# A change to a kernel

A Trainium2 kernel in raw Bass. Each change is traced through the code before it is run; then its result is given, and at the end why.

## The kernel

This version passes the check below. Parts that the changes do not touch are left out, as marked.

~~~python
import concourse.bass as bass
from concourse import mybir
from contextlib import ExitStack
def attention_layers(nc, x, ctx_nat, ctx_tr, self_mask, ctx_mask, front, dec, out):
    f32, i32 = mybir.dt.float32, mybir.dt.int32
    ALU, ACT, AX = mybir.AluOpType, mybir.ActivationFunctionType, mybir.AxisListType
    ds = bass.ds
    B, S, E = x.shape
    _, S2, C = ctx_nat.shape
    L, _, HDIM = dec["sa_q"].shape
    P = 128
    EK = E // P
    D = 64
    H = HDIM // D
    HC = HDIM // P
# ... lines 16 to 21 stand in the diff
    G = 4
    GB = H // G
    SG = NB * GB
    NH = NB * H
    V2 = HDIM // 512
# ... lines 27 to 35 stand in the diff
    FF_OUT = Q_END + FC // 2
    SA_LAG, CA_LAG = 3, 4
    SUM_LAG = 2
    PROBS, RAWS = 8, 3
    KEY_STEPS = {(1 if c < HC // 2 else NH - HC // 2) + c: c for c in range(HC)}
    EARLY = SA_LAG
    SUM_Q = SG + 2
    SUM_CA = SUM_Q + HC
    MAIN = {"proj0": FF_OUT - 1, "proj1": FF_OUT + 1, "score0": (SG + NH) // 2, "score1": (SG + NH) // 2,
# ... lines 45 to 47 left out
    BETWEEN = {"proj0": 1 + V2 + HC, "proj1": V2 + HC, "stats": 1, "tn": NB, "dve": 1 + 2 * EARLY, "pool": 1}
    FRONT_LOOP, START, MAIN_LOOP = range(3)
    class Place:
        def __init__(self, part, it=0):
            self.part, self.it, self.n = part, it, {}
        def base(self, name):
# ... lines 54 to 61 stand in the diff
            return self.base(name) + k + 1
        def next(self, name):
            self.n[name] = self.n.get(name, 0) + 1
            return self.n[name] - 1
        def check(self):
            want = (FRONT, BETWEEN, MAIN)[self.part]
            for name, n in self.n.items():
                assert n == want[name], (name, n, want[name])
    scope = ExitStack()
    with scope:
        def sb(name, shape, dt=f32):
            return scope.enter_context(nc.sbuf_tensor(name, shape, dt))
        def sem(name):
            return scope.enter_context(nc.semaphore(name))
        ident = sb("ident", [P, P])
        eps = sb("eps", [S, 2, NB])
        minus_half = sb("minus_half", [S, NB])
# ... lines 79 to 85 stand in the diff
        c_q = sb("c_q", [P, EK, HDIM])
        c_kT = sb("c_kT", [P, HC, C])
        c_v = sb("c_v", [P, H, 2, D])
        c_o = sb("c_o", [P, HC, E])
        f_1 = sb("f_1", [P, EK, FC * P])
        f_2 = sb("f_2", [P, FC, E])
        f_b1 = sb("f_b1", [P, FC])
        norm = sb("norm", [P, 2, EK])
        pre = sb("pre", [P, 2, EK])
        o_bias = sb("o_bias", [S, 3, E])
# ... lines 96 to 104 stand in the diff
        q_diag = k_diag
        v_all = sb("v", [P, NB * HDIM])
        v = v_all[0:S, :].rearrange("p (b n) -> p b n", b=NB)
        oT = sb("oT", [P, HC, T2])
# ... lines 109 to 112 left out
        raw = sb("raw", [S, RAWS, S2])
        prob = sb("prob", [KR, PROBS, G * S])
        probT = sb("probT", [KR, 2, KJ, G * S])
        negmax = sb("negmax", [P, G * SG + NH])
        total = sb("total", [P, G * SG + NH])
# ... lines 118 to 124 stand in the diff
        fw = [q_flat[:, 0:FW], q_flat[:, FW:2 * FW], oT[:, :, :].rearrange("p c t -> p (c t)")[:, 0:FW]]
        fwq = [a[:, 0:EK * E].rearrange("p (k n) -> p k n", k=EK) for a in fw]
# ... lines 127 to 136 stand in the diff
                 for n in ("proj0", "proj1", "score0", "score1", "tr0", "tr1", "sum0", "sum1")}
        ready = {n: sem(f"{n}_ready") for n in banks}
        taken = {n: sem(f"{n}_taken") for n in banks if "score" not in n}
        setup_ids = sem("setup_ids")
        setup_done = sem("setup_done")
        front_loaded = sem("front_loaded")
        x_loaded = sem("x_loaded")
        ctx_loaded = sem("ctx_loaded")
# ... lines 145 to 148 left out
        front_done = sem("front_done")
# ... lines 150 to 152 left out
        pool_step = sem("pool_step")
        passed = sem("passed")
        stats_ready = sem("stats_ready")
        rstd_ready = sem("rstd_ready")
        tn_ready = sem("tn_ready")
        resid_ready = sem("resid_ready")
        negmax_ready = sem("negmax_ready")
        exp_ready = sem("exp_ready")
        rtotal_ready = sem("rtotal_ready")
        prob_ready = sem("prob_ready")
        stored = sem("stored")
        SMALL = 6
        FRONT_DMAS = 3 * 6 + 2 + 1 + 5 + 2
        block = scope.enter_context(nc.Block())
        @block.sync
# ... lines 168 to 178 stand in the diff
            def load_pair_cmask(p):
                sp.dma_start(cmask[:, :, :], ctx_mask[ds(p * NB, NB)].partition_broadcast(P)).then_inc(cmask_loaded, 16)
            def chunks(a, l):
                return a[ds(l, 1)].rearrange("o (k p) n -> p (o k) n", p=P)
# ... lines 183 to 194 left out
            def load_ff(l):
                sp.dma_start(f_1[:, :, :], chunks(dec["ff_w1"], l)).then_inc(loaded["f_1"], 16)
                sp.dma_start(f_2[:, :, :], chunks(dec["ff_w2"], l)).then_inc(loaded["f_2"], 16)
            def load_small(l):
                sp.dma_start(f_b1[:, :], dec["ff_b1"][ds(l, 1)].rearrange("o p k -> p (o k)")).then_inc(loaded["small"], 16)
                for n, name in enumerate(("pre_g", "pre_b")):
                    sp.dma_start(pre[:, n, :], dec[name][ds(l, 1)].rearrange("o p k -> p (o k)"))\
# ... lines 202 to 208 stand in the diff
                for j, name in enumerate(("bq", "bk", "bv")):
# ... lines 210 to 216 stand in the diff
            for n, a in enumerate((front[0]["bo"], front[2]["bo"], front[1]["bv_row"], front[1]["gamma"], front[1]["beta"])):
                sp.dma_start(fbias[:, n, :], spread(a, KR)).then_inc(front_loaded, 16)
            for n, name in enumerate(("norm_g", "norm_b")):
                sp.dma_start(norm[:, n, :], dec[name]).then_inc(front_loaded, 16)
            load_qkv(0)
# ... lines 222 to 237 stand in the diff
                sp.wait_ge(cmask_used, at.it + 1)
                load_pair_cmask(p)
                sp.wait_ge(ready["proj1"], at.at("proj1", CA_OUT + 1))
                load_pair_ctx(p)
            def layer(l, last):
# ... lines 243 to 245 left out
                sp.wait_ge(ready["proj1"], at.at("proj1", Q_END))
                if last:
                    sp.wait_ge(smask_used, L * PAIRS)
# ... lines 249 to 268 left out
        def _(pool):
            pool.memset(ident[:, :], 0.0).then_inc(setup_ids, 1)
# ... lines 271 to 274 left out
            pool.memset(cbias[:, :, :], 0.0)
            pool.memset(c_v[:, :, :, :], 0.0)
            pool.memset(k_diag[:, :, :, :], 0.0).then_inc(setup_ids, 1)
            pool.wait_ge(setup_ids, 2)
            pool.affine_select(out=ident[:, :], in_=ident[:, :], compare_op=ALU.not_equal, fill=1.0, base=0,
# ... lines 280 to 302 stand in the diff
                pool.tensor_tensor(pr, pr, rtotal[0:S, G * g:G * g + G].unsqueeze(2).broadcast_to([S, G, S]), ALU.mult)\
                    .then_inc(prob_ready, 1)
            inverse_std(Place(START), 0)
            for g in range(EARLY - 1):
                normalise_group(Place(MAIN_LOOP), g)
            with pool.Fori(0, L) as l:
                with pool.Fori(0, PAIRS) as p:
                    at = Place(MAIN_LOOP, l * PAIRS + p)
                    pool.wait_ge(loaded["small"], (l + 1) * (16 * SMALL))
                    pool.wait_ge(taken["proj1"], at.emptied("proj1", 0))
                    pool.tensor_tensor(tw[:, :, :], t_all[:, ds(p * NB, NB), :],
                                       o_bias[:, 0, :].unsqueeze(1).broadcast_to([S, NB, E]), ALU.add).then_inc(resid_ready, 1)
# ... lines 315 to 331 left out
        def _(pe):
            def fill(at, name):
                if name in taken:
                    pe.wait_ge(taken[name], at.emptied(name, at.next(name)))
                return banks[name]
            def done(ins, name):
                ins.then_inc(ready[name], 1)
            def transposes_of(at, a, name="proj0"):
                bank = fill(at, name)
                for k in range(EK):
                    for b in range(NB):
                        ins = pe.transpose(bank[:, k * T2 + b * S:k * T2 + (b + 1) * S], a[:, b, k * P:(k + 1) * P],
                                           ident[0:S, 0:S])
                done(ins, name)
            def project(at, name, weights, moving):
                bank = fill(at, name)
                for k, (w, m) in enumerate(zip(weights, moving)):
                    ins = pe.matmul(bank[0:w.shape[1], 0:m.shape[1]], w, m, start=k == 0, stop=k == len(weights) - 1)
                done(ins, name)
            def out_rows(at, stationary, weights, written=False, slots=("proj1",), between=None):
                counts = dict(at.n)
                for b in range(NB):
                    if between and b == 1:
                        between()
                    if b < len(slots):
                        bank, col = fill(at, slots[b]), 0
                    else:
                        col = b * E
                    terms = [(a[:, b * S:(b + 1) * S], w) for a, w in zip(stationary, weights)]
                    for k, (a, w) in enumerate(terms):
                        if written and b == 0:
                            name, fills = f"proj{k % 2}", len(terms) // 2
                            pe.wait_ge(taken[name], at.emptied(name, counts[name] - fills + k // 2 + 1))
                        ins = pe.matmul(bank[0:S, col:col + E], a, w, start=k == 0, stop=k == len(terms) - 1)
                    if b >= NB - len(slots):
# ... lines 367 to 439 stand in the diff
                pe.wait_ge(tn_ready, at.at("tn", NB * (n + 1)))
                transposes_of(at, tn, name)
            def projected(at, name, w, m, c):
                project(at, name, [w[:, k, c * P:(c + 1) * P] for k in range(EK)], [m[:, k, :] for k in range(EK)])
# ... lines 444 to 446 left out
            def emptied(at, *names):
                for name in names:
                    pe.wait_ge(taken[name], at.emptied(name, at.n[name]))
# ... lines 450 to 587 left out
        def _(act):
            def filled(at, name):
                act.wait_ge(ready[name], at.at(name, at.next(name) + 1))
                return banks[name]
            def copy(o, i):
                return act.activation(o, i, ACT.Copy)
            def plus(o, i, bias):
                return act.activation(o, i, ACT.Identity, bias=bias)
            def softmax_row(at, k, o, i, scale, col):
                act.wait_ge(negmax_ready, at.at("negmax", k + 1))
                act.activation(o, i, ACT.Exp, bias=negmax[0:S, col:col + 1], scale=scale,
# ... lines 599 to 635 stand in the diff
                    ins = act.activation(o[:, k, :], bank[:, k * T2:(k + 1) * T2], ACT.Identity,
                                         scale=scale_bias[:, 0, k:k + 1], bias=scale_bias[:, 1, k:k + 1])
                ins.then_inc(taken[name], 1)
            def self_exponentials(at, t):
                act.wait_ge(ready[f"tr{t % 2}"], at.at(f"tr{t % 2}", t // 2 - PROBS // 2 + 1))
                act.wait_ge(negmax_ready, at.at("negmax", t + 1))
                bank = banks[f"score{t % 2}"]
                for h in range(G):
                    col = G * t + h
# ... lines 645 to 729 left out
        def _(dve):
            def filled(at, name):
                dve.wait_ge(ready[name], at.at(name, at.next(name) + 1))
                return banks[name]
            def gate(s, value):
                dve.wait_ge(s, value)
                dve.sem_inc(passed, 1)
            def link(at, ins):
                ins.then_inc(dve_step, 1)
                linked(at)
            def linked(at):
# ... lines 741 to 828 stand in the diff
                for b in range(NB):
                    normalise(tn[:, b, :], a, b).then_inc(tn_ready, 1)
            def diagonal(at, name, o, c):
                bank = filled(at, name)
# ... lines 833 to 835 left out
            def chunk(at, o, n):
                bank = filled(at, "proj1")
                dve.tensor_copy(o, bank[0:o.shape[0], 0:n]).then_inc(taken["proj1"], 1)
# ... lines 839 to 913 left out
                            dve.tensor_copy(probT[0:S, 1, 0, :], bank[0:S, 0:G * S]).then_inc(taken["tr1"], 1)
# ... lines 915 to 1012 left out
~~~

## The check

Each version is built for the chip and then run in the instruction-level simulator with its race detector on. The run must end, and the outputs must be finite and agree with the reference within bounds. A version can fail by a data race, a semaphore race, a deadlock, NaN or inf, wrong values, a read of memory that it has not written, or a refusal by the build. The simulator fills memory that was never written with NaN and refuses most reads of bytes that still belong to an earlier tile.

## Change 1, to the kernel above

~~~diff
--- before.py
+++ after.py
@@ -16,6 +16,7 @@
     FC = dec["ff_w1"].shape[2] // P
     NB = 2
     PAIRS = B // NB
+    assert B % (2 * NB) == 0
     T2 = NB * S
     KJ = 3
     KR = S2 // KJ
@@ -27,9 +28,11 @@
     FRONT_SCALE = float(E) ** -0.5
     SCALE = float(D) ** -0.5
     MASKED = -1.0e9 / SCALE
-    FRONT = {"proj0": 14, "proj1": 14, "score0": 3, "score1": 3, "tr0": 2, "tr1": 2, "sum0": 3, "sum1": 3,
-             "stats": 1, "tn": 1, "resid": 2, "negmax": 3 * NB, "exp": 3 * NB, "prob": 3 * NB, "rtotal": 0,
-             "dve": 4 * NB + 3, "pool": 1}
+    NU = 2
+    ROUNDS = PAIRS // NU
+    FRONT = {"proj0": 14 * NU, "proj1": 14 * NU, "score0": 3 * NU, "score1": 3 * NU, "tr0": 2 * NU, "tr1": 2 * NU,
+             "sum0": 3 * NU, "sum1": 3 * NU, "stats": NU, "tn": NU, "resid": 2 * NU, "negmax": 3 * NB * NU,
+             "exp": 3 * NB * NU, "prob": 3 * NB * NU, "rtotal": 0, "dve": (4 * NB + 3) * NU, "pool": NU}
     SA_OUT = 0
     CA_OUT = 1 + V2 + 3 * HC // 2
     Q_END = CA_OUT + 1 + HC // 2
@@ -54,8 +57,8 @@
             if self.part == FRONT_LOOP:
                 return self.it * FRONT[name]
             if self.part == START:
-                return PAIRS * FRONT[name]
-            return PAIRS * FRONT[name] + BETWEEN.get(name, 0) + self.it * MAIN[name]
+                return ROUNDS * FRONT[name]
+            return ROUNDS * FRONT[name] + BETWEEN.get(name, 0) + self.it * MAIN[name]
         def at(self, name, k):
             return self.base(name) + k
         def emptied(self, name, k):
@@ -79,7 +82,8 @@
         masked = sb("masked", [S, 1])
         t_all = sb("t_all", [S, B, E])
         ctxT = sb("ctxT", [P, B * S2])
-        ctxN = sb("ctxN", [KR, NB, KJ, C])
+        ctxN2 = sb("ctxN", [KR, NU, NB, KJ, C])
+        ctxN = ctxN2[:, 0]
         w_q = sb("w_q", [P, EK, HDIM])
         w_kv = sb("w_kv", [P, EK, 2 * HDIM])
         w_o = sb("w_o", [P, HC, E])
@@ -96,9 +100,11 @@
         tw = sb("tw", [S, NB, E])
         tn = sb("tn", [S, NB, E])
         stats = sb("stats", [S, NB, 6])
-        mv = sb("mv", [S, NB, 2])
-        veps = sb("veps", [S, NB])
-        rstd = sb("rstd", [S, NB])
+        mv2 = sb("mv", [S, NU, NB, 2])
+        mv = mv2[:, 0]
+        veps = sb("veps", [S, NU, NB])
+        rstd2 = sb("rstd", [S, NU, NB])
+        rstd = rstd2[:, 0]
         tnT = sb("tnT", [P, EK, T2])
         tnT_next = sb("tnT_next", [P, EK, T2])
         k_diag = sb("k_diag", [P, HC, 2, T2])
@@ -118,7 +124,8 @@
         rtotal = sb("rtotal", [P, G * SG + NH])
         smask = sb("smask", [S, NB, S], i32)
         smask0 = sb("smask0", [S, NB, S], i32)
-        cmask = sb("cmask", [P, NB, S2], i32)
+        cmask2 = sb("cmask", [P, NU, NB, S2], i32)
+        cmask = cmask2[:, 0]
         cbias = sb("cbias", [S, NB, S2])
         FW = 2 * EK * E + 2 * E
         q_flat = qcT[:, :, :].rearrange("p h t -> p (h t)")
@@ -127,10 +134,16 @@
         fwo = [a[:, EK * E:2 * EK * E].rearrange("p (k n) -> p k n", k=EK) for a in fw]
         fwk = [a[:, 2 * EK * E:2 * EK * E + E] for a in fw]
         fwv = [a[:, 2 * EK * E + E:FW] for a in fw]
-        fkT = v_all[:, 0:NB * EK * S2].rearrange("p (b k n) -> p b k n", b=NB, k=EK)
-        fqT = v_all[:, NB * EK * S2:NB * EK * S2 + EK * T2].rearrange("p (k n) -> p k n", k=EK)
-        fcT = sb("fcT", [P, T2])
-        faT = tnT_next
+        one = f_1[:, :, :].rearrange("p k n -> p (k n)")
+        two = f_2[:, :, :].rearrange("p k n -> p (k n)")
+        k_end, q_end = NB * EK * S2, NB * EK * S2 + EK * T2
+        fkT = [a[:, 0:k_end].rearrange("p (b k n) -> p b k n", b=NB, k=EK) for a in (v_all, two)]
+        fqT = [a.rearrange("p (k n) -> p k n", k=EK) for a in (v_all[:, k_end:q_end], one[:, 0:EK * T2])]
+        ftnT = [tnT, one[:, EK * T2:2 * EK * T2].rearrange("p (k n) -> p k n", k=EK)]
+        faT = [tnT_next, one[:, 2 * EK * T2:3 * EK * T2].rearrange("p (k n) -> p k n", k=EK)]
+        fcT = [sb("fcT", [P, T2]), one[:, 3 * EK * T2:3 * EK * T2 + T2]]
+        ftw = [tw, two[0:S, k_end:k_end + NB * E].rearrange("p (b e) -> p b e", b=NB)]
+        fraw = [raw[:, 0], raw[:, 1], raw[:, 2], one[0:S, 3 * EK * T2 + T2:3 * EK * T2 + T2 + S2]]
         fcol = sb("fcol", [P, 3, 3, EK])
         fbias = prob[:, PROBS - 3:PROBS, :].rearrange("p a n -> p (a n)")[:, 0:5 * E].rearrange("p (a n) -> p a n", a=5)
         banks = {n: scope.enter_context(nc.psum_tensor(n, [P, 512], f32))
@@ -168,11 +181,11 @@
         def _(sp):
             def spread(a, rows):
                 return a.partition_broadcast(rows)
-            def load_pair_x(p):
-                sp.dma_start(tw[:, :, :], x[ds(p * NB, NB)].rearrange("b s e -> s b e")).then_inc(x_loaded, 16)
-                sp.dma_start(cmask[:, :, :], ctx_mask[ds(p * NB, NB)].partition_broadcast(P)).then_inc(x_loaded, 16)
-            def load_pair_ctx(p):
-                sp.dma_start(ctxN[:, :, :, :], ctx_nat[ds(p * NB, NB)].rearrange("b (j r) c -> r b j c", r=KR))\
+            def load_pair_x(p, u):
+                sp.dma_start(ftw[u][:, :, :], x[ds(p * NB, NB)].rearrange("b s e -> s b e")).then_inc(x_loaded, 16)
+                sp.dma_start(cmask2[:, u], ctx_mask[ds(p * NB, NB)].partition_broadcast(P)).then_inc(x_loaded, 16)
+            def load_pair_ctx(p, u=0):
+                sp.dma_start(ctxN2[:, u], ctx_nat[ds(p * NB, NB)].rearrange("b (j r) c -> r b j c", r=KR))\
                     .then_inc(ctx_loaded, 16)
             def load_pair_smask(p):
                 sp.dma_start(smask[:, :, :], self_mask[ds(p * NB, NB)].rearrange("b q k -> q b k")).then_inc(smask_loaded, 16)
@@ -202,7 +215,8 @@
                         .then_inc(loaded["small"], 16)
                 for n, name in enumerate(("sa_ob", "ca_ob", "ff_b2")):
                     sp.dma_start(o_bias[:, n, :], dec[name][ds(l, 1)].partition_broadcast(S)).then_inc(loaded["small"], 16)
-            load_pair_x(0)
+            for u in range(NU):
+                load_pair_x(u, u)
             for n in range(3):
                 sp.dma_start(fwq[n], front[n]["Wq"].rearrange("(k p) n -> p k n", p=P)).then_inc(front_loaded, 16)
                 sp.dma_start(fwk[n], front[n]["Wk"]).then_inc(front_loaded, 16)
@@ -210,7 +224,8 @@
                     sp.dma_start(fcol[:, n, j, :], front[n][name]).then_inc(front_loaded, 16)
                 if n == 0:
                     sp.dma_start(ctxT[:, :], ctx_tr).then_inc(front_loaded, 16)
-                    load_pair_ctx(0)
+                    for u in range(NU):
+                        load_pair_ctx(u, u)
                 sp.dma_start(fwv[n], front[n]["Wv"]).then_inc(front_loaded, 16)
                 if n != 1:
                     sp.dma_start(fwo[n], front[n]["Wo"].rearrange("(k p) n -> p k n", p=P)).then_inc(front_loaded, 16)
@@ -222,16 +237,17 @@
             load_w_o(0)
             sp.wait_ge(setup_done, 1)
             load_ca(0)
-            load_ff(0)
             load_small(0)
-            with sp.Fori(1, PAIRS) as p:
-                sp.wait_ge(front_done, p)
-                load_pair_x(p)
-                load_pair_ctx(p)
+            with sp.Fori(1, ROUNDS) as i:
+                for u in range(NU):
+                    sp.wait_ge(front_done, (i - 1) * NU + u + 1)
+                    load_pair_x(i * NU + u, u)
+                    load_pair_ctx(i * NU + u, u)
             sp.wait_ge(front_done, PAIRS)
             load_pair_ctx(0)
             load_pair_smask(0)
             load_pair_cmask(0)
+            load_ff(0)
             def next_pair(at, p):
                 sp.wait_ge(smask_used, at.it + 1)
                 load_pair_smask(p)
@@ -280,23 +296,26 @@
                                pattern=[[-1, P]], channel_multiplier=1).then_inc(setup_done, 1)
             for name in taken:
                 pool.sem_inc(taken[name], 1)
-            def inverse_std(at, which):
+            def inverse_std(at, which, u=0):
                 k = at.next("stats")
                 pool.wait_ge(stats_ready, at.at("stats", k + 1))
-                pool.tensor_tensor(veps[:, :], mv[:, :, 1], eps[:, which, :], ALU.add).then_inc(pool_step, 1)
+                pool.tensor_tensor(veps[:, u], mv2[:, u, :, 1], eps[:, which, :], ALU.add).then_inc(pool_step, 1)
                 pool.wait_ge(pool_step, at.at("pool", at.next("pool") + 1))
-                pool.tensor_tensor(rstd[:, :], veps[:, :], minus_half[:, :], ALU.pow).then_inc(rstd_ready, 1)
-            def add_bias(bias):
+                pool.tensor_tensor(rstd2[:, u], veps[:, u], minus_half[:, :], ALU.pow).then_inc(rstd_ready, 1)
+            def add_bias(bias, tw=tw):
                 pool.tensor_tensor(tw[:, :, :], tw[:, :, :], bias.unsqueeze(1).broadcast_to([S, NB, E]), ALU.add)\
                     .then_inc(resid_ready, 1)
             pool.wait_ge(front_loaded, 16 * FRONT_DMAS)
-            with pool.Fori(0, PAIRS) as p:
-                at = Place(FRONT_LOOP, p)
-                pool.wait_ge(ready["proj0"], at.at("proj0", 1))
-                add_bias(fbias[0:S, 0, :])
-                inverse_std(at, 1)
-                pool.wait_ge(ready["proj0"], at.at("proj0", 10))
-                add_bias(fbias[0:S, 1, :])
+            with pool.Fori(0, ROUNDS) as i:
+                at = Place(FRONT_LOOP, i)
+                for u in range(NU):
+                    pool.wait_ge(ready["proj0"], at.at("proj0", u + 1))
+                    add_bias(fbias[0:S, 0, :], ftw[u])
+                for u in range(NU):
+                    inverse_std(at, 1, u)
+                for u in range(NU):
+                    pool.wait_ge(ready["proj0"], at.at("proj0", 9 * NU + u + 1))
+                    add_bias(fbias[0:S, 1, :], ftw[u])
             def normalise_group(at, g):
                 pr = prob[0:S, g % PROBS, :].rearrange("p (h k) -> p h k", h=G)
                 pool.wait_ge(rtotal_ready, at.at("rtotal", g + 1))
@@ -367,73 +386,94 @@
                         done(ins, slots[b - NB + len(slots)])
             pe.wait_ge(setup_done, 1)
             pe.wait_ge(front_loaded, 16 * FRONT_DMAS)
-            with pe.Fori(0, PAIRS) as p:
-                at = Place(FRONT_LOOP, p)
-                pe.wait_ge(x_loaded, (p + 1) * 32)
-                pe.wait_ge(ctx_loaded, (p + 1) * 16)
+            with pe.Fori(0, ROUNDS) as i:
+                at = Place(FRONT_LOOP, i)
+                pe.wait_ge(x_loaded, (i + 1) * (32 * NU))
+                pe.wait_ge(ctx_loaded, (i + 1) * (16 * NU))
                 for n in range(3):
-                    if n == 1:
-                        pe.wait_ge(taken["proj1"], at.emptied("proj1", at.n["proj1"]))
-                    if n == 2:
-                        pe.wait_ge(tn_ready, p + 1)
-                    transposes_of(at, tw)
+                    before = at.n.get("proj1", 0)
+                    for u in range(NU):
+                        if n == 1:
+                            pe.wait_ge(taken["proj1"], at.emptied("proj1", before - NU + u + 1))
+                        if n == 2:
+                            pe.wait_ge(tn_ready, at.at("tn", u + 1))
+                        transposes_of(at, ftw[u])
                     pe.wait_ge(taken["proj0"], at.emptied("proj0", at.n["proj0"]))
-                    for e in range(EK):
-                        project(at, f"proj{e}", [fwq[n][:, k, e * P:(e + 1) * P] for k in range(EK)],
-                                [tnT[:, k, :] for k in range(EK)])
-                    for b in range(NB):
+                    start = {f"proj{e}": at.n.get(f"proj{e}", 0) for e in range(EK)}
+                    def front_query(u):
                         for e in range(EK):
-                            project(at, f"proj{e}", [fwk[n][:, e * P:(e + 1) * P]], [ctxT[:, ds(p * (NB * S2) + b * S2, S2)]])
-                    for b in range(NB):
-                        for e in range(EK):
-                            pe.wait_ge(taken[f"proj{e}"], at.emptied(f"proj{e}", at.n[f"proj{e}"] - (NB - 1 - b)))
-                        name = f"score{b}"
-                        if n == 1:
-                            pe.wait_ge(negmax_ready, at.at("negmax", b + 1))
-                        elif n == 2:
-                            pe.wait_ge(exp_ready, at.at("exp", NB + b + 1))
+                            project(at, f"proj{e}", [fwq[n][:, k, e * P:(e + 1) * P] for k in range(EK)],
+                                    [ftnT[u][:, k, :] for k in range(EK)])
+                    def front_keys(u):
+                        for b in range(NB):
+                            for e in range(EK):
+                                project(at, f"proj{e}", [fwk[n][:, e * P:(e + 1) * P]],
+                                        [ctxT[:, ds((i * NU + u) * (NB * S2) + b * S2, S2)]])
+                    def front_scores(u):
+                        for b in range(NB):
+                            for name in start:
+                                pe.wait_ge(taken[name], at.emptied(name, start[name] + (1 + NB) * u + 2 + b))
+                            name = f"score{b}"
+                            k = (n * NU + u) * NB + b
+                            if k >= NB:
+                                if (k - NB) // (NU * NB) == 1:
+                                    pe.wait_ge(exp_ready, at.at("exp", k - NB + 1))
+                                else:
+                                    pe.wait_ge(negmax_ready, at.at("negmax", k - NB + 1))
+                            if n != 1:
+                                project(at, name, [fqT[u][:, e, b * S:(b + 1) * S] for e in range(EK)],
+                                        [fkT[u][:, b, e, :] for e in range(EK)])
+                            else:
+                                bank = banks[name]
+                                for j in range(KJ):
+                                    for e in range(EK):
+                                        ins = pe.matmul(bank[0:KR, j * S:(j + 1) * S], fkT[u][:, b, e, j * KR:(j + 1) * KR],
+                                                        fqT[u][:, e, b * S:(b + 1) * S], start=e == 0, stop=e == EK - 1)
+                                done(ins, name)
+                    front_query(0)
+                    front_keys(0)
+                    front_query(1)
+                    front_scores(0)
+                    front_keys(1)
+                    front_scores(1)
+                    before = dict(at.n)
+                    if n != 1:
+                        for u in range(NU):
+                            for b in range(NB):
+                                name = f"tr{b}"
+                                pe.wait_ge(prob_ready, at.at("prob", (n * NU + u) * NB + b + 1))
+                                bank = fill(at, name)
+                                for j in range(KJ):
+                                    ins = pe.transpose(bank[0:KR, j * S:(j + 1) * S],
+                                                       prob[0:S, NB * u + b, j * KR:(j + 1) * KR], ident[0:S, 0:S])
+                                done(ins, name)
+                    for u in range(NU):
+                        for b in range(NB):
+                            if n != 1:
+                                pe.wait_ge(taken[f"tr{b}"], at.emptied(f"tr{b}", before.get(f"tr{b}", 0) + u + 1))
+                            else:
+                                pe.wait_ge(prob_ready, at.at("prob", (n * NU + u) * NB + b + 1))
+                            project(at, f"sum{b}", [ctxN2[:, u, b, j, :] for j in range(KJ)],
+                                    [probT[:, b, j, u * S:(u + 1) * S] for j in range(KJ)])
+                    for u in range(NU):
+                        for b in range(NB):
+                            pe.wait_ge(taken[f"sum{b}"], at.emptied(f"sum{b}", before.get(f"sum{b}", 0) + u + 1))
                         if n != 1:
-                            project(at, name, [fqT[:, e, b * S:(b + 1) * S] for e in range(EK)],
-                                    [fkT[:, b, e, :] for e in range(EK)])
+                            for e in range(EK):
+                                project(at, f"proj{e}", [fwv[n][:, e * P:(e + 1) * P]], [fcT[u][:, :]])
                         else:
-                            bank = banks[name]
-                            for j in range(KJ):
-                                for e in range(EK):
-                                    ins = pe.matmul(bank[0:KR, j * S:(j + 1) * S], fkT[:, b, e, j * KR:(j + 1) * KR],
-                                                    fqT[:, e, b * S:(b + 1) * S], start=e == 0, stop=e == EK - 1)
-                            done(ins, name)
+                            bank = fill(at, "proj1")
+                            for b in range(NB):
+                                o = bank[0:S, b * E:(b + 1) * E]
+                                pe.matmul(o, fcT[u][:, b * S:(b + 1) * S], fwv[n], start=True, stop=False)
+                                for j in range(KJ):
+                                    ins = pe.matmul(o, probT[:, b, j, u * S:(u + 1) * S], fbias[0:KR, 2, :], start=False,
+                                                    stop=j == KJ - 1)
+                            done(ins, "proj1")
                     if n != 1:
-                        for b in range(NB):
-                            name = f"tr{b}"
-                            pe.wait_ge(prob_ready, at.at("prob", NB * n + b + 1))
-                            bank = fill(at, name)
-                            for j in range(KJ):
-                                ins = pe.transpose(bank[0:KR, j * S:(j + 1) * S], prob[0:S, b, j * KR:(j + 1) * KR],
-                                                   ident[0:S, 0:S])
-                            done(ins, name)
-                    for b in range(NB):
-                        if n != 1:
-                            pe.wait_ge(taken[f"tr{b}"], at.emptied(f"tr{b}", at.n[f"tr{b}"]))
-                        else:
-                            pe.wait_ge(prob_ready, at.at("prob", NB * n + b + 1))
-                        project(at, f"sum{b}", [ctxN[:, b, j, :] for j in range(KJ)],
-                                [probT[:, b, j, 0:S] for j in range(KJ)])
-                    for b in range(NB):
-                        pe.wait_ge(taken[f"sum{b}"], at.emptied(f"sum{b}", at.n[f"sum{b}"]))
-                    if n != 1:
-                        for e in range(EK):
-                            project(at, f"proj{e}", [fwv[n][:, e * P:(e + 1) * P]], [fcT[:, :]])
-                        for e in range(EK):
-                            pe.wait_ge(taken[f"proj{e}"], at.emptied(f"proj{e}", at.n[f"proj{e}"]))
-                        out_rows(at, [faT[:, e, :] for e in range(EK)], [fwo[n][:, e, :] for e in range(EK)])
-                    else:
-                        bank = fill(at, "proj1")
-                        for b in range(NB):
-                            o = bank[0:S, b * E:(b + 1) * E]
-                            pe.matmul(o, fcT[:, b * S:(b + 1) * S], fwv[n], start=True, stop=False)
-                            for j in range(KJ):
-                                ins = pe.matmul(o, probT[:, b, j, 0:S], fbias[0:KR, 2, :], start=False, stop=j == KJ - 1)
-                        done(ins, "proj1")
+                        for u in range(NU):
+                            pe.wait_ge(taken["proj0"], at.emptied("proj0", before["proj0"] + u + 1))
+                            out_rows(at, [faT[u][:, e, :] for e in range(EK)], [fwo[n][:, e, :] for e in range(EK)])
                 at.check()
             pe.wait_ge(front_done, PAIRS)
             def normed(at, n, name):
@@ -599,37 +639,52 @@
                                accum_out=total[0:S, col:col + 1]).then_inc(exp_ready, 1)
             act.wait_ge(setup_done, 1)
             act.wait_ge(front_loaded, 16 * FRONT_DMAS)
-            with act.Fori(0, PAIRS) as p:
-                at = Place(FRONT_LOOP, p)
+            with act.Fori(0, ROUNDS) as i:
+                at = Place(FRONT_LOOP, i)
                 for n in range(3):
-                    bank = filled(at, "proj0")
-                    copy(tnT[:, :, :].rearrange("p k t -> p (k t)"), bank[:, 0:EK * T2]).then_inc(taken["proj0"], 1)
-                    bank = filled(at, "proj0")
-                    plus(fqT[:, 0, :], bank[:, 0:T2], fcol[:, n, 0, 0:1]).then_inc(taken["proj0"], 1)
-                    for b in range(NB):
+                    def front_query(u):
                         bank = filled(at, "proj0")
-                        plus(fkT[:, b, 0, :], bank[:, 0:S2], fcol[:, n, 1, 0:1]).then_inc(taken["proj0"], 1)
-                    for b in range(NB):
-                        if n != 1:
-                            softmax_row(at, NB * n + b, prob[0:S, b, 0:S2], raw[:, b, :], -1.0, b)
-                        else:
-                            bank = banks[f"score{b}"]
-                            act.wait_ge(negmax_ready, at.at("negmax", NB * n + b + 1))
-                            for j in range(KJ):
-                                ins = act.activation(prob[0:KR, b, j * S:(j + 1) * S], bank[0:KR, j * S:(j + 1) * S],
-                                                     ACT.Exp, bias=negmax[0:KR, NB + KJ * b + j:NB + KJ * b + j + 1],
-                                                     scale=FRONT_SCALE,
-                                                     accum_out=total[0:KR, NB + KJ * b + j:NB + KJ * b + j + 1])
-                            ins.then_inc(exp_ready, 1)
+                        plus(fqT[u][:, 0, :], bank[:, 0:T2], fcol[:, n, 0, 0:1]).then_inc(taken["proj0"], 1)
+                    def front_keys(u):
+                        for b in range(NB):
+                            bank = filled(at, "proj0")
+                            plus(fkT[u][:, b, 0, :], bank[:, 0:S2], fcol[:, n, 1, 0:1]).then_inc(taken["proj0"], 1)
+                    def front_softmax(u):
+                        for b in range(NB):
+                            m, k = NB * u + b, (n * NU + u) * NB + b
+                            if n != 1:
+                                softmax_row(at, k, prob[0:S, m, 0:S2], fraw[m], -1.0, m)
+                            else:
+                                bank = banks[f"score{b}"]
+                                act.wait_ge(negmax_ready, at.at("negmax", k + 1))
+                                for j in range(KJ):
+                                    col = NU * NB + KJ * m + j
+                                    ins = act.activation(prob[0:KR, m, j * S:(j + 1) * S], bank[0:KR, j * S:(j + 1) * S],
+                                                         ACT.Exp, bias=negmax[0:KR, col:col + 1], scale=FRONT_SCALE,
+                                                         accum_out=total[0:KR, col:col + 1])
+                                ins.then_inc(exp_ready, 1)
+                    for u in range(NU):
+                        bank = filled(at, "proj0")
+                        copy(ftnT[u].rearrange("p k t -> p (k t)") if u else ftnT[u][:, :, :].rearrange("p k t -> p (k t)"),
+                             bank[:, 0:EK * T2]).then_inc(taken["proj0"], 1)
+                    front_query(0)
+                    front_keys(0)
+                    front_query(1)
+                    front_softmax(0)
+                    front_keys(1)
+                    front_softmax(1)
                     if n != 1:
-                        bank = filled(at, "tr0")
-                        copy(probT[:, 0, :, 0:S], bank[0:KR, 0:KJ * S].rearrange("p (j s) -> p j s", j=KJ))\
-                            .then_inc(taken["tr0"], 1)
-                    bank = filled(at, "sum0")
-                    copy(fcT[:, 0:S], bank[:, 0:S]).then_inc(taken["sum0"], 1)
+                        for u in range(NU):
+                            bank = filled(at, "tr0")
+                            copy(probT[:, 0, :, u * S:(u + 1) * S], bank[0:KR, 0:KJ * S].rearrange("p (j s) -> p j s", j=KJ))\
+                                .then_inc(taken["tr0"], 1)
+                    for u in range(NU):
+                        bank = filled(at, "sum0")
+                        copy(fcT[u][:, 0:S], bank[:, 0:S]).then_inc(taken["sum0"], 1)
                     if n != 1:
-                        bank = filled(at, "proj0")
-                        plus(faT[:, 0, :], bank[:, 0:T2], fcol[:, n, 2, 0:1]).then_inc(taken["proj0"], 1)
+                        for u in range(NU):
+                            bank = filled(at, "proj0")
+                            plus(faT[u][:, 0, :], bank[:, 0:T2], fcol[:, n, 2, 0:1]).then_inc(taken["proj0"], 1)
             def normed(at, o, scale_bias, name):
                 bank = filled(at, name)
                 for k in range(EK):
@@ -741,88 +796,109 @@
                 gate(dve_step, at.at("dve", at.next("dve") + 1))
             def plus(o, i, bias):
                 return dve.tensor_scalar(o, i, bias, None, ALU.add)
-            def statistics(at, a):
+            def statistics(at, a, u=0):
                 for b in range(NB):
                     ins = dve.bn_stats(stats[:, b, :], a[:, b, :])
-                variances(at, ins)
-            def variances(at, ins):
+                variances(at, ins, u)
+            def variances(at, ins, u=0):
                 link(at, ins)
                 for b in range(NB):
-                    ins = dve.bn_aggr(mv[:, b, :], stats[:, b, :])
+                    ins = dve.bn_aggr(mv2[:, u, b, :], stats[:, b, :])
                 ins.then_inc(stats_ready, 1)
             def wait_rstd(at):
                 dve.wait_ge(rstd_ready, at.at("stats", at.next("stats") + 1))
-            def normalise(o, a, b):
-                return dve.tensor_scalar(o, a[:, b, :], mv[:, b, 0:1], rstd[:, b:b + 1], ALU.subtract, ALU.mult)
+            def normalise(o, a, b, u=0):
+                return dve.tensor_scalar(o, a[:, b, :], mv2[:, u, b, 0:1], rstd2[:, u, b:b + 1], ALU.subtract, ALU.mult)
             dve.wait_ge(setup_done, 1)
             dve.wait_ge(front_loaded, 16 * FRONT_DMAS)
-            with dve.Fori(0, PAIRS) as p:
-                at = Place(FRONT_LOOP, p)
-                dve.wait_ge(x_loaded, (p + 1) * 32)
+            with dve.Fori(0, ROUNDS) as i:
+                at = Place(FRONT_LOOP, i)
+                dve.wait_ge(x_loaded, (i + 1) * (32 * NU))
                 for n in range(3):
-                    bank = filled(at, "proj1")
-                    plus(fqT[:, 1, :], bank[:, 0:T2], fcol[:, n, 0, 1:2]).then_inc(taken["proj1"], 1)
-                    for b in range(NB):
+                    def front_query(u):
                         bank = filled(at, "proj1")
-                        plus(fkT[:, b, 1, :], bank[:, 0:S2], fcol[:, n, 1, 1:2]).then_inc(taken["proj1"], 1)
-                    for b in range(NB):
+                        plus(fqT[u][:, 1, :], bank[:, 0:T2], fcol[:, n, 0, 1:2]).then_inc(taken["proj1"], 1)
+                    def front_keys(u):
+                        for b in range(NB):
+                            bank = filled(at, "proj1")
+                            plus(fkT[u][:, b, 1, :], bank[:, 0:S2], fcol[:, n, 1, 1:2]).then_inc(taken["proj1"], 1)
+                    def columns_of(m):
+                        return slice(NU * NB + KJ * m, NU * NB + KJ * (m + 1))
+                    def front_maxima(u):
+                        for b in range(NB):
+                            m = NB * u + b
+                            if n != 1:
+                                k = at.next(f"score{b}")
+                                gate(ready[f"score{b}"], at.at(f"score{b}", k + 1))
+                                dve.tensor_tensor_reduce(out=fraw[m], in0=banks[f"score{b}"][0:S, 0:S2], in1=cbias[:, b, :],
+                                                         scale=-FRONT_SCALE, scalar=3.4e38, op0=ALU.add, op1=ALU.min,
+                                                         accum_out=negmax[0:S, m:m + 1]).then_inc(negmax_ready, 1)
+                            else:
+                                bank = filled(at, f"score{b}")
+                                link(at, dve.reduce_max(rtotal[0:KR, columns_of(m)],
+                                                        bank[0:KR, 0:KJ * S].rearrange("p (j s) -> p j s", j=KJ), AX.X))
+                                dve.tensor_scalar(negmax[0:KR, columns_of(m)], rtotal[0:KR, columns_of(m)], -FRONT_SCALE,
+                                                  None, ALU.mult).then_inc(negmax_ready, 1)
+                    def front_probabilities(u):
+                        for b in range(NB):
+                            m = NB * u + b
+                            dve.wait_ge(exp_ready, at.at("exp", (n * NU + u) * NB + b + 1))
+                            if n != 1:
+                                link(at, dve.reciprocal(rtotal[0:S, m:m + 1], total[0:S, m:m + 1]))
+                                dve.tensor_scalar(prob[0:S, m, 0:S2], prob[0:S, m, 0:S2], rtotal[0:S, m:m + 1], None,
+                                                  ALU.mult).then_inc(prob_ready, 1)
+                            else:
+                                link(at, dve.reciprocal(rtotal[0:KR, columns_of(m)], total[0:KR, columns_of(m)]))
+                                dve.tensor_tensor(probT[:, b, :, u * S:(u + 1) * S],
+                                                  prob[0:KR, m, 0:KJ * S].rearrange("p (j s) -> p j s", j=KJ),
+                                                  rtotal[0:KR, columns_of(m)].unsqueeze(2).broadcast_to([KR, KJ, S]), ALU.mult)\
+                                    .then_inc(prob_ready, 1)
+                    front_query(0)
+                    front_keys(0)
+                    front_query(1)
+                    front_maxima(0)
+                    front_keys(1)
+                    front_probabilities(0)
+                    front_maxima(1)
+                    front_probabilities(1)
+                    if n != 1:
+                        for u in range(NU):
+                            bank = filled(at, "tr1")
+                            dve.tensor_copy(probT[:, 1, :, u * S:(u + 1) * S],
+                                            bank[0:KR, 0:KJ * S].rearrange("p (j s) -> p j s", j=KJ)).then_inc(taken["tr1"], 1)
+                    for u in range(NU):
+                        bank = filled(at, "sum1")
+                        dve.tensor_copy(fcT[u][:, S:T2], bank[:, 0:S]).then_inc(taken["sum1"], 1)
+                    if n != 1:
+                        for u in range(NU):
+                            bank = filled(at, "proj1")
+                            plus(faT[u][:, 1, :], bank[:, 0:T2], fcol[:, n, 2, 1:2]).then_inc(taken["proj1"], 1)
+                    for u in range(NU):
                         if n != 1:
-                            k = at.next(f"score{b}")
-                            gate(ready[f"score{b}"], at.at(f"score{b}", k + 1))
-                            dve.tensor_tensor_reduce(out=raw[:, b, :], in0=banks[f"score{b}"][0:S, 0:S2], in1=cbias[:, b, :],
-                                                     scale=-FRONT_SCALE, scalar=3.4e38, op0=ALU.add, op1=ALU.min,
-                                                     accum_out=negmax[0:S, b:b + 1]).then_inc(negmax_ready, 1)
-                        else:
-                            bank = filled(at, f"score{b}")
-                            cols = slice(NB + KJ * b, NB + KJ * (b + 1))
-                            link(at, dve.reduce_max(rtotal[0:KR, cols],
-                                                    bank[0:KR, 0:KJ * S].rearrange("p (j s) -> p j s", j=KJ), AX.X))
-                            dve.tensor_scalar(negmax[0:KR, cols], rtotal[0:KR, cols], -FRONT_SCALE, None, ALU.mult)\
-                                .then_inc(negmax_ready, 1)
-                    for b in range(NB):
-                        k = NB * n + b
-                        if n != 1:
-                            dve.wait_ge(exp_ready, at.at("exp", k + 1))
-                            link(at, dve.reciprocal(rtotal[0:S, b:b + 1], total[0:S, b:b + 1]))
-                            dve.tensor_scalar(prob[0:S, b, 0:S2], prob[0:S, b, 0:S2], rtotal[0:S, b:b + 1], None, ALU.mult)\
-                                .then_inc(prob_ready, 1)
-                        else:
-                            cols = slice(NB + KJ * b, NB + KJ * (b + 1))
-                            dve.wait_ge(exp_ready, at.at("exp", k + 1))
-                            link(at, dve.reciprocal(rtotal[0:KR, cols], total[0:KR, cols]))
-                            dve.tensor_tensor(probT[:, b, :, 0:S], prob[:, b, 0:KJ * S].rearrange("p (j s) -> p j s", j=KJ),
-                                              rtotal[0:KR, cols].unsqueeze(2).broadcast_to([KR, KJ, S]), ALU.mult)\
-                                .then_inc(prob_ready, 1)
-                    if n != 1:
-                        bank = filled(at, "tr1")
-                        dve.tensor_copy(probT[:, 1, :, 0:S], bank[0:KR, 0:KJ * S].rearrange("p (j s) -> p j s", j=KJ))\
-                            .then_inc(taken["tr1"], 1)
-                    bank = filled(at, "sum1")
-                    dve.tensor_copy(fcT[:, S:T2], bank[:, 0:S]).then_inc(taken["sum1"], 1)
-                    if n != 1:
+                            dve.wait_ge(resid_ready, at.at("resid", at.next("resid") + 1))
                         bank = filled(at, "proj1")
-                        plus(faT[:, 1, :], bank[:, 0:T2], fcol[:, n, 2, 1:2]).then_inc(taken["proj1"], 1)
-                        dve.wait_ge(resid_ready, at.at("resid", at.next("resid") + 1))
-                    bank = filled(at, "proj1")
-                    dve.tensor_tensor(tw[:, :, :], bank[0:S, 0:NB * E].rearrange("p (b e) -> p b e", b=NB), tw[:, :, :],
-                                      ALU.add).then_inc(taken["proj1"], 1)
+                        dve.tensor_tensor(ftw[u][:, :, :], bank[0:S, 0:NB * E].rearrange("p (b e) -> p b e", b=NB),
+                                          ftw[u][:, :, :], ALU.add).then_inc(taken["proj1"], 1)
+                        if n == 1:
+                            dve.wait_ge(taken["proj1"], at.emptied("proj1", at.n["proj1"]))
+                            statistics(at, ftw[u], u)
                     if n == 1:
-                        dve.wait_ge(taken["proj1"], at.emptied("proj1", at.n["proj1"]))
-                        statistics(at, tw)
-                        wait_rstd(at)
-                        for b in range(NB):
-                            ins = normalise(tn[:, b, :], tw, b)
-                        link(at, ins)
-                        link(at, dve.tensor_tensor(tn[:, :, :], tn[:, :, :],
-                                                   fbias[0:S, 3, :].unsqueeze(1).broadcast_to([S, NB, E]), ALU.mult))
-                        dve.tensor_tensor(tw[:, :, :], tn[:, :, :],
-                                          fbias[0:S, 4, :].unsqueeze(1).broadcast_to([S, NB, E]), ALU.add)\
-                            .then_inc(tn_ready, 1)
-                dve.wait_ge(taken["proj1"], at.emptied("proj1", at.n["proj1"]))
-                dve.tensor_copy(t_all[:, ds(p * NB, NB), :], tw[:, :, :])
-                pair_ctx = ctxT[:, ds(p * (NB * S2), NB * S2)]
-                dve.scalar_tensor_tensor(pair_ctx, cmask[:, :, :].rearrange("p b s -> p (b s)"), 0.0, pair_ctx,
-                                         ALU.not_equal, ALU.mult).then_inc(front_done, 1)
+                        for u in range(NU):
+                            wait_rstd(at)
+                            for b in range(NB):
+                                ins = normalise(tn[:, b, :], ftw[u], b, u)
+                            link(at, ins)
+                            link(at, dve.tensor_tensor(tn[:, :, :], tn[:, :, :],
+                                                       fbias[0:S, 3, :].unsqueeze(1).broadcast_to([S, NB, E]), ALU.mult))
+                            dve.tensor_tensor(ftw[u][:, :, :], tn[:, :, :],
+                                              fbias[0:S, 4, :].unsqueeze(1).broadcast_to([S, NB, E]), ALU.add)\
+                                .then_inc(tn_ready, 1)
+                for u in range(NU):
+                    dve.wait_ge(taken["proj1"], at.emptied("proj1", at.n["proj1"] - NU + u + 1))
+                    dve.tensor_copy(t_all[:, ds((i * NU + u) * NB, NB), :], ftw[u][:, :, :])
+                    pair_ctx = ctxT[:, ds((i * NU + u) * (NB * S2), NB * S2)]
+                    dve.scalar_tensor_tensor(pair_ctx, cmask2[:, u].rearrange("p b s -> p (b s)"), 0.0, pair_ctx,
+                                             ALU.not_equal, ALU.mult).then_inc(front_done, 1)
             dve.wait_ge(front_done, PAIRS)
             def normed(at, a):
                 wait_rstd(at)
~~~

### Trace

1. Hunks in order.
- `assert B % (2 * NB) == 0`; `NU = 2`, `ROUNDS = PAIRS // NU`; `FRONT` counts doubled.
- `Place.base` uses `ROUNDS * FRONT[name]`.
- `ctxN2`, `cmask2`, `mv2`, `veps`, `rstd2` gain a unit axis; the old names `ctxN`, `cmask`, `mv`, `rstd` become unit-0 views.
- Unit-1 front buffers placed in `f_1` (`one`) and `f_2` (`two`).
- SP loads two pairs first, then two per round; `load_ff(0)` moves behind `front_done`.
- Pool: bias and `inverse_std` per unit.
- PE, ACT, DVE: front loops handle two units, interleaved; banks proj, score, tr, sum and their semaphores.

2. Do the counts agree? proj0 per n≠1: 2 transposes, 2 queries, 4 keys, 2 value projections, giving 10. For n=1: 8. Total 28 = 14·2. proj1: n≠1 gives 2+4+2+2 = 10, n=1 gives 2+4+2 = 8, again 28. tr: two fills per bank in n=0 and n=2, so 4. sum: 6. DVE links per unit: 4 in probabilities for n≠1, 4 in n=1, 1 in statistics, 2 in normalising, giving 11 = 4·NB+3. `ROUNDS * NU = PAIRS`, so the main-loop bases keep their values.

3. PE, n=1 start: `emptied("proj1", before - NU + u + 1)` with `before` = 10 asks for 9, then 10. proj1 fills in n=0 are q0=0, k0=1,2, q1=3, k1=4,5, values 6,7, out rows 8,9. Unit u's residual is fill 8+u, so the wait names the right one. At n=2, `at.at("tn", u + 1)` names each unit's last write of `ftw[u]`.

4. Scores: `start[name] + (1 + NB) * u + 2 + b`. For u=0: start+2 and start+3 cover q0, k0b0, then k0b1. For u=1: start+5 covers q1 (index 3) and k1b0 (4); start+6 covers k1b1. Both proj0 and proj1 are waited on, so both halves of `fqT` and `fkT` have landed.

5. Score bank reuse: k=2 waits for negmax 1; k=4 (n=1,u=0) waits negmax 3; k=6 gives (6-2)//4=1 and waits exp 5; k=8 waits exp 7; k=10 gives 8//4=2 and waits negmax 9. Only n=1 has ACT reading the score bank, so the branches match. At k=0,1 of the next round no wait is printed: is n=2's DVE read still open? PE already waited for `prob_ready` up to 12 before its transposes, and DVE issues that increment after the maximum fed an exponential. That closes it.

6. Deadlock in the interleaving? PE runs q0, k0, q1, s0, k1, s1. DVE runs q0, k0, q1, maxima0, k1, probabilities0, maxima1. ACT runs q0, k0, q1, softmax0, k1, softmax1. PE needs DVE's q1 read before k1; DVE then takes maxima0 from s0, already issued. ACT's softmax0 needs only maxima0, after which it drains k1. s1 in n=1 needs exp from softmax0, which does not depend on s1. DVE's probabilities0 needs the same exp. No cycle appears.

7. Tail of a sub-layer: PE fills tr0, tr1 for u=0, then u=1. DVE has finished all probabilities first, then copies tr1 twice; ACT copies tr0 twice. `before.get("tr0",0)+u+1` gives the right copy. Sums wait likewise, with `before["sum.."]+u+1`. Value projections of both units precede the out rows; `before["proj0"]+u+1` covers `faT[u]` half 0, and `fill(at, "proj1")` in `out_rows` waits for every earlier proj1 fill, covering half 1. In n=1 `probT` is ordered by `prob_ready` ahead of the sums.

8. Pool: `9 * NU + u + 1` = 19, 20. Transposes of n=2 are proj0 fills 18 and 19, so the bias lands after PE read `ftw[u]`. DVE waits `resid_ready` per unit: values 1,2 in n=0 and 3,4 in n=2. Pool's order (two biases, two `inverse_std`, two biases) matches DVE, which issues both `statistics` before its first `wait_rstd`. The moved read `mv2[:, u, b, 0:1]` follows `rstd_ready`, itself behind `stats_ready`.

9. Shared `stats` and `tn` across units on DVE: bn_stats of u=1 overwrites what bn_aggr of u=0 read; normalise of u=1 overwrites `tn` read by u=0's last op. These are write-after-read pairs on one in-order queue. The Trainium skill's VectorE page warns of stale read-after-write without a semaphore; each such pair here (`link(at, ins)`, both tn steps) carries one. The same page says the next op does not start until the pipe empties unless it is not held, so the later write trails the earlier read in streaming order. The write-after-write on `tn` is behind a `link`.

10. `prob` slots: m is 0..3, while `fbias` occupies slots 5..7, so no overlap. negmax columns: `NU * NB + KJ * m` up to 16. V2 = HDIM // 512 with HDIM at least 512 gives H ≥ 8, so `G * SG + NH` ≥ 32. `fraw[m]` is rewritten only after DVE waited exp for its earlier reader.

11. Overlaps within `one`: ftnT uses [EK·T2, 2EK·T2), fqT [0, EK·T2), faT next, then fcT with T2, then a raw row of S2. Disjoint. In `two`: keys up to `k_end`, then `ftw[1]`. Disjoint. Do they fit? Needs are 7·T2+S2 and 4·S2+2·E elements with EK=2 against FC·256. Dimensions are not printed. `fbias` needs 5·256 ≤ 12·S, so S ≥ 107. S=120, S2=360, FC=8 would give 2040 and 1952 against 2048; S=128, S2=384 would need 2176. The printed lines do not decide.

12. `load_ff(0)` ordering: SP waits `front_done` = PAIRS. The last DVE op of u=1 carries it; `ftw[1]`'s copy to `t_all` is the preceding DVE instruction, completing in queue order. PE's last reads of `one`/`two` are those of the last out rows (`faT[1]`), whose bank DVE read. ACT's read of `fraw[3]` precedes an `exp_ready` DVE waited for. Earlier DMAs write no part of `f_1`, and of `f_2` only `ftw[1]`, by the `x` loads, whose `x_loaded` DVE waited for before it counted `front_done`; the removed early `load_ff(0)` would have written both.

13. Refills: for round i, `(i - 1) * NU + u + 1` waits 1 then 2 for i=1. Unit 0's `tw`, `cmask2[:,0]` and `ctxN2[:,0]` are then free; unit 1 is untouched until 2. `x_loaded` totals 64 per round and both PE and DVE wait for the full 64, so mixed DMA increments cannot satisfy a wait early. All earlier increments were waited for before `front_done`. For PAIRS=4: i=1 only, pairs 2 and 3.

14. Space grows by the second `ctxN` unit (about 3 KiB at C=128) and the second `cmask` unit (about 3 KiB). The total depends on unprinted dimensions and cannot be formed; the reuse of f_1 and f_2 shows memory is scarce. Engines and operands: Pool touches only SBUF, `ftw[1]` starts at partition 0.

15. Weighing: no race, cycle or miscounted wait was found. The riskiest new access is the DMA of `load_ff(0)` over unit-1 buffers, closed by `sp.wait_ge(front_done, PAIRS)`. What remains is fit: inside f_1, and in SBUF overall. The forecast is a pass, with a build refusal as the main alternative.

Verdict before the run: it passes the check (chance of passing: 77 in 100).

### Result

The version failed with a data race.

~~~text
RaceCondition: Single-core race (core 0)
WRITE(tn) without proper synchronization with prior op READ(tn) which is DVE instruction #68, but this WRITE is only synchronized with DVE instructions through #67.
Prior Instruction I-3273 : DVE TensorTensor out=[dt.float32@tw_set:[[512, 112], [1, 512]]] in=[dt.float32@tn_set:[[512, 112], [1, 512]], dt.float32@prob_set+3264:[[3584, 112], [0, 2], [1, 256]]] op=AluOpType.add  update:S[tn_ready]++1
Current Instruction I-3277 : DVE TensorScalarPtr wait:S[rstd_ready]>=R[DVE_tmp_3274] out=[dt.float32@tn_set:[[512, 112], [1, 256]]] in=[dt.float32@f_2_set+1500:[[2048, 112], [1, 256]], dt.float32@mv_set+4:[[8, 112], [1, 1]], dt.float32@rstd_set+2:[[4, 112], [1, 1]]] op0=AluOpType.subtract reverse0=False op1=AluOpType.mult reverse1=False apply_transpose=False is_tensor_scalar_addr=False is_scalar_tensor_tensor=False is_tensor_tensor_scan=False negate_second_output=False 
~~~

## Trying a fix

Both instructions are DVE's. The prior one, #68, is unit 0's closing add: it reads `tn` and writes `ftw[0]`, counting `tn_ready`. The current one is unit 1's first `normalise`: its input in `f_2_set` at 1500 is `ftw[1]`. Its wait on `rstd_ready` concerns Pool, and the last `link` reaches only the multiply before the add, #67. Step 9 noticed this write after read but accepted queue order as its ordering; the message rejects that.

The line that set it off is the `for u in range(NU):` around `wait_rstd(at)`, which reuses one `tn` at once. Unit 1 must wait for unit 0's `tn_ready` count, `at.at("tn", 1)`; the add already increments it, so no new count arises. The shared `stats` is covered: unit 1's `bn_stats` follows a wait on `taken["proj1"]`, incremented after unit 0's `bn_aggr`.

~~~diff
--- before.py
+++ after.py
@@ -885,4 +885,6 @@
                     if n == 1:
                         for u in range(NU):
+                            if u:
+                                dve.wait_ge(tn_ready, at.at("tn", u))
                             wait_rstd(at)
                             for b in range(NB):
~~~

The wait names unit 0's add in the same round, so DVE is synchronized through #68 before unit 1 writes `tn`. That add is already issued and needs nothing later, so no cycle arises. `at.at` adds nothing to a count, and no space is added. Between rounds the links of n=2 separate the uses of `tn`. The main risk is a later fault in the interleaved n=2 or the hand-over to `load_ff(0)` that the first race hid. Chance of passing: 83 in 100.

The patched version passed the check.

The pass confirms that a wait on unit 0's `tn_ready` count is all the order the check lacked; the patched version was not run on a chip. The race is cured, since DVE now waits for the earlier read before the new write. `tn` stays shared, so unit 1's first `normalise` can no longer overlap the end of unit 0's add; the interleaving otherwise stays. The printed code shows no second place to mend.

## Why change 1 failed

The deciding rule comes from the message: a DVE write needs a wait or an explicit drain that covers the earlier DVE read of the same bytes, and queue order alone does not count.

The kernel before change 1 used the same three operations on one `tn`, but once per iteration. Its next write of `tn` came only after DVE had waited, by `link` in n=2 and on `taken["proj1"]`, for its own later instructions.

Whether a chip would be harmed is unclear. The hazard that the VectorE page reports as measured is a stale read-after-write, and this pair is a write after a read; the same page lets an instruction that is not held start earlier.

The trace in hindsight. Step 9 met the exact pair, "normalise of u=1 overwrites `tn` read by u=0's last op", and closed it with "write-after-read pairs on one in-order queue". It leaned on streaming order with the proviso "unless it is not held", and did not test the proviso. By the model on the Trainium skill's VectorE page the second write is not held, since all operands start in quadrant 0, so the drain argument gives no cover.

The code showed the gap: `link(at, ...)` follows the two earlier `tn` steps, while the third carries only `.then_inc(tn_ready, 1)`, which DVE did not wait for. Step 9 put `stats` in the same class, though there a semaphore wait does stand between the units.

Step 11 left the fit open. The message gives S=112, `k_end`=1500 and 2048-element rows of `f_2`; 1500+512=2012 fits.

To carry over. When a body that used a scratch buffer once per iteration is repeated per unit, check for each buffer still shared that a wait or an explicit drain covers the last read of one unit before the first write of the next, even on one engine's queue.
